# A change to a kernel

A Trainium2 kernel in raw Bass. Each change is traced through the code before it is run; then its result is given, and at the end why.

## The inputs

From the reference program:

~~~python
kernel_name = 'mk_gnn_ffn_d4_gnn_r32_202eb6'
~~~

The reference program's inputs, by name, type and shape:

~~~text
x: float32 [3125, 256]
src: int32 [50000]
dst: int32 [50000]
L0_gnn_W: float32 [256, 256]
L0_gnn_att_src: float32 [4, 64]
L0_gnn_att_dst: float32 [4, 64]
L0_gnn_bias: float32 [256]
L0_ffn_router_w: float32 [8, 256]
L0_ffn_w1: float32 [8, 256, 256]
L0_ffn_b1: float32 [8, 256]
L0_ffn_w2: float32 [8, 256, 256]
L0_ffn_b2: float32 [8, 256]
L1_gnn_W1: float32 [256, 256]
L1_gnn_a1_src: float32 [4, 64]
L1_gnn_a1_dst: float32 [4, 64]
L1_gnn_W2: float32 [256, 256]
L1_gnn_a2_src: float32 [1, 256]
L1_gnn_a2_dst: float32 [1, 256]
L1_ffn_U_i: float32 [256, 256]
L1_ffn_V_i: float32 [256, 256]
L1_ffn_b_i: float32 [256]
L1_ffn_U_f: float32 [256, 256]
L1_ffn_V_f: float32 [256, 256]
L1_ffn_b_f: float32 [256]
L1_ffn_U_c: float32 [256, 256]
L1_ffn_V_c: float32 [256, 256]
L1_ffn_b_c: float32 [256]
L1_ffn_U_o: float32 [256, 256]
L1_ffn_V_o: float32 [256, 256]
L1_ffn_b_o: float32 [256]
L2_gnn_W1: float32 [256, 256]
L2_gnn_b1: float32 [256]
L2_gnn_W2: float32 [256, 256]
L2_gnn_b2: float32 [256]
L2_gnn_W3: float32 [256, 256]
L2_gnn_b3: float32 [256]
L2_ffn_Wr: float32 [256, 8]
L2_ffn_br: float32 [8]
L2_ffn_ln_g: float32 [8, 256]
L2_ffn_ln_b: float32 [8, 256]
L2_ffn_W1: float32 [8, 256, 1024]
L2_ffn_b1: float32 [8, 1024]
L2_ffn_W2: float32 [8, 1024, 256]
L2_ffn_b2: float32 [8, 256]
L3_gnn_W: float32 [256, 256]
L3_ffn_Wg: float32 [256, 8]
L3_ffn_bg: float32 [8]
L3_ffn_W1: float32 [8, 256, 512]
L3_ffn_b1: float32 [8, 512]
L3_ffn_W2: float32 [8, 512, 256]
L3_ffn_b2: float32 [8, 256]
~~~

## The kernel

This version passes the check below. Parts that the changes do not touch are left out, as marked.

~~~python
import concourse.bass as bass
from concourse import mybir
from contextlib import ExitStack, contextmanager
N, E, D = 3125, 50000, 256
P, T = 125, 25
HUGE = 1.0e30
CAP = 3.0e38
TOL = 2.0 ** -18
EPS = 1e-5
W, FOLD, ROWE = 17, 782, 3070
SLOTS = 56
GROUPS = [range(4 * g, min(4 * g + 4, T)) for g in range(7)]
# ... lines 13 to 16 left out
f32, bf16, i32, f16 = mybir.dt.float32, mybir.dt.bfloat16, mybir.dt.int32, mybir.dt.float16
# ... lines 18 to 20 left out
    def by(self, k=1, times=1):
        self.count += k * times
        return self.sem, k
    def at(self, n):
        return self.sem, self.base + n
# ... lines 26 to 29 left out
        self.block, self.given = block, set()
# ... lines 31 to 41 left out
    def sync(self, fn):
        return self.body("sync", self.block.sync, fn)
# ... lines 44 to 48 left out
class Core:
# ... lines 50 to 52 left out
    def sig(self, name, kind=""):
        key = self.way + kind, name
        if key not in self.signals:
            spare = self.spare.setdefault(self.way + kind, [])
            self.signals[key] = spare.pop() if spare else Sig(self.nc.alloc_semaphore(f"{self.way}{kind}_{name}"))
        s = self.signals[key]
        s.base = s.count
        return s
# ... lines 61 to 66 left out
    def softs(self, name, n):
        return [self.sig(f"{name}{i}", "_soft") for i in range(n)]
    @contextmanager
    def block(self):
        with self.nc.Block() as block:
            bodies = Bodies(block)
            yield bodies
            bodies.fill()
    def sigs(self, name, n):
        return [self.sig(f"{name}{i}") for i in range(n)]
    def sb(self, ctx, shape, dt=f32):
        self.tensors += 1
        return ctx.enter_context(self.nc.sbuf_tensor(f"sb{self.tensors}", shape, dt))
    def bank(self, i, n=512, rows=128):
        return self.PS[0:rows, i, 0:n]
def broadcast_row(ap, parts):
    return ap.unsqueeze(0).broadcast_to([parts, ap.shape[0]])
def two_starts(e, out, src, sig):
    for lo, hi in ((0, 112), (112, P)):
        e.dma_start(out[lo:hi], src[lo:hi]).then_inc(*sig.by(16))
def indirect(ap):
    return bass.IndirectOffsetOnAxis(ap, 0)
def iota(e, out, pattern, base=0, up=0):
    return e.iota(out, pattern, base=base, channel_multiplier=up, allow_small_or_imprecise_dtypes=True)
class LayerNorm:
    def __init__(self, k, ctx, src, dst, tag="ln", loaded=None):
        self.loaded = loaded
        self.src, self.dst, self.k = src, dst, k
# ... lines 95 to 103 stand in the diff
        for t in range(T):
            m = e.bn_aggr(self.mv[:, t, :], self.st[:, t, :])
        m.then_inc(*self.stats.by())
# ... lines 107 to 109 left out
        for t in range(T):
            e.tensor_scalar(self.dst[:, t, :], self.src[:, t, :], self.mv[:, t, 0:1], self.rs[:, t, 1:2],
                            ALU.subtract, ALU.mult).then_inc(*self.normed.by())
    def scalar(self, e):
        e.wait_ge(*self.stats.at(2))
        e.activation(self.rs[:, :, 0], self.mv[:, :, 1], ACT.Sqrt,
                     bias=self.k.epsc[0:P, :]).then_inc(*self.root.by())
class Transposed:
    def __init__(self, k, src, XT, normed=None):
        self.k, self.src, self.XT, self.normed = k, src, XT, normed
# ... lines 120 to 136 left out
    def scalar(self, e):
        for g in range(7):
            e.wait_ge(*self.full.at(2 * g + 1))
            out, src = self.piece(g, 0)
            e.activation(out, src, ACT.Copy).then_inc(*self.out[0].by())
    def vector(self, e):
        for g in range(7):
            e.wait_ge(*self.full.at(2 * g + 2))
            out, src = self.piece(g, 1)
            e.tensor_copy(out, src).then_inc(*self.out[1].by())
# ... lines 147 to 149 left out
class RowsGemm:
    def __init__(self, k, turned, w, loaded):
        self.k, self.turned, self.w, self.loaded = k, turned, w, loaded
# ... lines 153 to 158 left out
    def tensor(self, e):
        k = self.k
        e.wait_ge(*self.loaded)
# ... lines 162 to 175 left out
class SmallGemm:
    def __init__(self, k, turned, w, n, bank, free, loaded):
        self.k, self.turned, self.w, self.n, self.b, self.free, self.loaded = k, turned, w, n, bank, free, loaded
        self.full = k.sig("small_full")
    def tensor(self, e):
# ... lines 181 to 184 left out
        e.wait_ge(*self.loaded)
# ... lines 186 to 190 left out
def constants(k):
    nc, step = k.nc, k.sig("const_step")
    with k.block() as block:
        @block.gpsimd
        def _(e):
            e.memset(k.ident[:, :], 0.0).then_inc(*step.by())
            e.wait_ge(*step.at(1))
            e.affine_select(out=k.ident[:, :], in_=k.ident[:, :], compare_op=ALU.not_equal,
                            fill=1.0, base=0, pattern=[[-1, 128]], channel_multiplier=1)
            e.memset(k.ones[:, :], 1.0)
            e.memset(k.epsc[:, :], EPS)
class EdgeTable:
    def __init__(self, k, c):
        self.k, self.flat = k, k.EP.rearrange("r c -> (r c)")
        self.se, self.de = k.sb(c, [P, 400], i32), k.sb(c, [P, 400], i32)
        self.next1, self.next63 = k.sb(c, [P, 400], i32), k.sb(c, [P, 400], i32)
        self.rec = k.sb(c, [P, 400, 4])
        self.sf, self.df = k.sb(c, [P, 400]), k.sb(c, [P, 400])
# ... lines 209 to 219 stand in the diff
            k.sig(s) for s in ("src_in", "dst_in", "next_in", "ends_out", "pad_out", "rec_out"))
        self.numbered, self.gs, self.pad_set, self.next_set, self.rec_set = (
            k.sig(s) for s in ("numbered", "gstep", "pad_set", "next_set", "rec_set"))
# ... lines 223 to 229 stand in the diff
        e.dma_start(self.se[:, :], self.k.a["src"].rearrange("(p c) -> p c", p=P)).then_inc(*self.src_in.by(16))
    def sync_next(self, e):
        dst = self.k.a["dst"]
# ... lines 233 to 253 left out
    def gpsimd(self, e):
        iota(e, self.nodes[:, :], [[P, T]], up=1).then_inc(*self.numbered.by())
        iota(e, self.part[:, :], [[0, 1]], up=1)
        iota(e, self.steps[:, :], [[64, 2 * W]], base=64)
        e.memset(self.edge[:, :], 0.0).then_inc(*self.gs.by())
        e.wait_ge(*self.gs.at(1))
        e.memset(self.edge[:, P - 1:P], 1.0).then_inc(*self.gs.by())
# ... lines 261 to 270 stand in the diff
        e.matmul(k.PS[0:P, 4, 0:P], self.df[:, 399:400].broadcast_to([P, P]), k.ident[0:P, 0:P], start=True,
                 stop=True).then_inc(*self.lasts.by())
# ... lines 273 to 281 stand in the diff
                 stop=True).then_inc(*self.summed.by())
    def vector_first(self, e):
        vs, rec, sf, over = self.vs, self.rec, self.sf, self.over
        e.memset(self.next1[:, :], 1 << 20)
        e.memset(self.next63[:, :], -1).then_inc(*self.next_set.by())
        e.memset(self.pad[:, :], -1.0).then_inc(*self.pad_set.by())
        e.memset(self.tot[:, T:T + 1], float(E))
        e.memset(self.pos[:, T:T + 1], float(E))
        e.wait_ge(*self.dst_in.at(16))
        e.tensor_copy(self.df[:, :], self.de[:, :]).then_inc(*self.floats.by())
# ... lines 292 to 297 left out
        e.tensor_tensor(self.passed[:, :, :], self.k.PS[0:P, 4, 0:P].unsqueeze(1).broadcast_to([P, T, P]),
                        self.nodes[:, :].unsqueeze(2).broadcast_to([P, T, P]), ALU.is_lt).then_inc(*vs.by())
        e.wait_ge(*vs.now())
        e.tensor_reduce(self.row[:, :], self.passed[:, :, :], AX.X, ALU.add).then_inc(*vs.by())
        e.wait_ge(*vs.now())
        e.tensor_scalar(self.row[:, :], self.row[:, :], float(P - 1), None, ALU.min).then_inc(*vs.by())
        e.wait_ge(*vs.now())
        e.tensor_copy(self.rowi[:, :], self.row[:, :]).then_inc(*self.rows_set.by())
        for x in range(3):
            e.tensor_scalar(over[x][:, :], sf[:, :], float(FOLD * (x + 1)), None, ALU.is_ge).then_inc(*vs.by())
        for x in range(3):
            e.wait_ge(*vs.now())
            e.scalar_tensor_tensor(sf[:, :], over[x][:, :], -float(FOLD), sf[:, :], ALU.mult,
# ... lines 311 to 316 left out
        e.scalar_tensor_tensor(sf[:, :], over[1][:, :], 4032.0, sf[:, :], ALU.mult, ALU.add).then_inc(*vs.by())
        e.wait_ge(*vs.now())
        e.scalar_tensor_tensor(rec[:, :, 2], over[2][:, :], 258048.0, sf[:, :], ALU.mult,
                               ALU.add).then_inc(*self.rec_set.by())
# ... lines 321 to 337 stand in the diff
        e.tensor_tensor(over[0][:, :], self.next1[:, :], self.de[:, :], ALU.is_lt)
        e.tensor_tensor(over[1][:, :], self.next63[:, :], self.de[:, :], ALU.is_equal).then_inc(*vs.by())
        e.wait_ge(*vs.now())
        for x in range(2):
            e.tensor_reduce(self.bad[:, x:x + 1], over[x][:, :], AX.X, ALU.max).then_inc(*self.tallied.by())
    def vector_third(self, e):
        k, vs, af, tot = self.k, self.vs, self.af, self.tot
        e.wait_ge(*self.summed.at(1))
        e.tensor_copy(tot[:, 0:T], k.PS[:, 4, 0:T])
        e.tensor_tensor(k.deg[:, :], k.PS[0:P, 4, 128:128 + T], self.pos[:, 0:T], ALU.subtract)
        e.tensor_reduce(self.flags[:, 0:1], k.PS[0:1, 4, 64:66], AX.X, ALU.max)
        e.tensor_scalar(af[:, :], k.PS[:, 4, 0:T], 1.0 / W, -0.55, ALU.mult, ALU.add).then_inc(*vs.by())
        e.wait_ge(*vs.now())
        e.tensor_scalar(af[:, :], af[:, :], 0.0, None, ALU.max).then_inc(*vs.by())
        e.wait_ge(*vs.now())
        e.tensor_copy(k.at[:, :], af[:, :]).then_inc(*vs.by())
        e.wait_ge(*vs.now())
        e.tensor_copy(af[:, :], k.at[:, :]).then_inc(*vs.by())
        e.wait_ge(*vs.now())
        e.scalar_tensor_tensor(self.pos[:, 0:T], af[0:P, :], -float(W), self.pos[:, 0:T], ALU.mult, ALU.add)
# ... lines 358 to 363 left out
        e.tensor_reduce(self.flags[:, 1:2], self.full[:, :], AX.X, ALU.max).then_inc(*vs.by())
# ... lines 365 to 367 left out
        e.tensor_scalar(self.flags[:, 1:2], self.flags[:, 1:2], float(128 * W), None, ALU.is_gt).then_inc(*vs.by())
        e.wait_ge(*vs.now())
        e.tensor_scalar(k.lists[:, :], self.row[:, :], 2.0 * W - 1, None, ALU.min)
        e.tensor_reduce(self.flags[:, 0:1], self.flags[:, :], AX.X, ALU.max).then_inc(*vs.by())
# ... lines 372 to 482 left out
    def sync(self, e, t):
        m = t // 2
        e.wait_ge(*self.neg_made.at(m + 1))
        two_starts(e, self.k.NEG[t], self.mask[:, :], self.neg_out)
        e.wait_ge(*self.cols_out.at(7 * (m + 1)))
        two_starts(e, self.k.ADJ16.rearrange("t p i -> p t i")[:, :, t * P:t * P + P], self.cols[:, :, :],
                   self.adj_out)
# ... lines 490 to 509 left out
            def _(e):
                e.wait_ge(*summed.at(1))
                e.activation(tmp[:, :, 0:2], tmp[:, :, 0:2], ACT.Sqrt).then_inc(*rooted.by())
class Heads:
    def __init__(self, k, ctx, turned, WT, WN, AB, H, C, HA, SD):
        self.k, self.turned, self.H, self.C, self.HA, self.SD = k, turned, H, C, HA, SD
# ... lines 516 to 522 left out
    def sync(self, e):
        for t, ap, s in zip((self.wn[:, :, :], self.ab[:, :, :], self.w[:, :, 0:D]),
                            (self.inputs[1], self.inputs[2], self.inputs[0]),
                            (self.wn_in, self.ab_in, self.w_in)):
            e.dma_start(t, ap.rearrange("(k p) n -> p k n", p=128)).then_inc(*s.by(16))
    def ones(self):
        return self.HA[:, :, 0:self.terms].rearrange("p t (h c) -> p t h c", c=self.C + 1)
    def gpsimd(self, e):
        e.memset(self.ones()[:, :, :, self.C:self.C + 1], 1.0).then_inc(*self.ones_set.by())
# ... lines 532 to 540 left out
    def scalar_first(self, e):
        e.wait_ge(*self.wa_full.at(1))
        src = self.k.PS[:, 7, 0:128].rearrange("p (x n) -> p x n", x=2)[:, :, 0:2 * self.H]
        e.activation(self.w[:, :, D:self.n], src, ACT.Copy).then_inc(*self.wa_out.by())
# ... lines 545 to 571 left out
    def vector(self, e):
        e.wait_ge(*self.out.at(13))
        e.tensor_copy(self.SD[:, :, :], self.HA[:, :, self.terms:self.terms + 2 * self.H]).then_inc(
            *self.terms_out.by())
class ToTable:
    def __init__(self, k, heads):
        self.k, self.heads, self.out = k, heads, k.sig("table_out")
    def sync(self, e):
        h = self.heads
        rows = self.k.HR.rearrange("(t p) c -> p t c", p=P)
        for i0, i1 in ((0, 4), (4, 7), (7, 10), (10, 12), (12, 13)):
            t0, t1 = 2 * i0, min(2 * i1, T)
            e.wait_ge(*h.out.at(i1))
            two_starts(e, rows[:, t0:t1, :], h.HA[:, t0:t1, 0:h.terms + h.H], self.out)
    def sync_end(self, e):
        e.wait_ge(*self.out.now())
def by_edges(k, HA, SD, loops, close, odd):
    nc = k.nc
    with ExitStack() as ctx:
# ... lines 591 to 624 left out
        with k.block() as block:
            @block.gpsimd
            def _(e):
# ... lines 628 to 630 left out
                for i in range(-2, T + 1):
                    if i + 2 < T:
# ... lines 633 to 638 left out
                        e.indirect_dma_start(egs[b % 6][:, :, :].rearrange("p w k -> p (w k)"), None, k.EP,
                                             indirect(k.at[:, b:b + 1])).then_inc(*eg_in[b % 6].by(16))
                    if 0 <= i < T:
# ... lines 642 to 644 left out
                        for w in range(W):
                            e.indirect_dma_start(hgs[i % 4][:, w, :], None, k.HR,
                                                 indirect(ids[i % 3][:, w:w + 1])).then_inc(*hg_in[i % 4].by(16))
# ... lines 648 to 917 left out
        self.k, self.bias = k, bias
# ... lines 919 to 946 left out
        self.H1, self.rec = H1, k.sb(ctx, [P, 4, 1])
# ... lines 948 to 975 left out
def dense_attention(k, HA, SD):
    nc = k.nc
    with ExitStack() as ctx:
# ... lines 979 to 981 left out
        with ExitStack() as c:
            SR = k.sb(c, [P, N])
            negs = [k.sb(c, [P, N], bf16) for _ in range(3)]
            junk = [k.sb(c, [P, N], bf16) for _ in range(2)]
# ... lines 986 to 989 left out
            with k.block() as block:
# ... lines 991 to 1004 left out
                def _(e):
                    to_rows(k, e, None, None, sc[:, :], None, None, 0, terms_set.at(1), turned[0], None, None)
                    to_rows(k, e, None, None, c1[:, :], None, None, 1, terms_set.at(2), turned[1], None, None)
                    to_rows(k, e, None, None, c2[:, :], None, None, 2, terms_set.at(3), turned[2], None, None)
                @block.scalar
                def _(e):
                    for x in range(3):
                        to_rows(k, None, e, None, None, tmps[x], None, x, None, turned[x], copied[x], None)
                @block.vector
                def _(e):
# ... lines 1015 to 1018 left out
                    for b in range(T):
# ... lines 1020 to 1022 left out
                        e.tensor_tensor_reduce(out=junk[b % 2][:, :], in0=SR[:, :], in1=negs[b % 3][:, :], scale=1.0,
                                               scalar=-HUGE, op0=ALU.subtract, op1=ALU.max,
                                               accum_out=M[:, b:b + 1]).then_inc(*neg_used.by())
# ... lines 1026 to 1045 left out
        with k.block() as block:
            @block.sync
            def _(e):
                for R, ROW, sg in ((R1, k.ROWS[1], row_in[0]), (R2, k.ROWS[2], row_in[1])):
                    two_starts(e, R[:, :].rearrange("p (t i) -> p t i", i=P), row_of(ROW), sg)
                for u, (x, j) in enumerate(units):
                    lo, n = span(x)
                    if u >= 5:
                        e.wait_ge(*masked.at(u - 4))
                    two_starts(e, ads[u % 5][:, 0:n], k.ADJ16[j][:, lo:lo + n], ad_in[u % 5])
            @block.scalar
            def _(e):
                e.wait_ge(*row_in[0].at(32))
                for u in range(len(units) + 3):
                    if u < len(units):
# ... lines 1061 to 1064 left out
                        e.activation(work[u % 9][:, 0:n], R1[:, lo:lo + n], ACT.Relu,
                                     bias=s8[:, j:j + 1]).then_inc(*relued.by())
                    if u >= 3:
# ... lines 1068 to 1071 left out
                        e.activation(w[:, 0:n], w[:, 0:n], ACT.Exp, bias=s2[:, j:j + 1]).then_inc(*exped.by())
            @block.vector
            def _(e):
                e.wait_ge(*row_in[1].at(32))
                for u in range(len(units) + 3):
# ... lines 1077 to 1082 left out
                    if u >= 3:
# ... lines 1084 to 1090 left out
                        if j == T - 1:
                            e.wait_ge(*multiplied.at(T * (x + 1)))
                            for n, t in enumerate(sets[x]):
# ... lines 1094 to 1101 left out
                                e.tensor_tensor(k.X[:, t, :], k.X[:, t, :], o[:, :], ALU.add).then_inc(*vs.by())
# ... lines 1103 to 1112 left out
class AnyOrder:
    def __init__(self, k, ctx):
# ... lines 1115 to 1122 left out
        with k.block() as block:
            @block.sync
            def _(e):
                e.dma_start(self.se[:, :], k.a["src"].rearrange("(p c) -> p c", p=P)).then_inc(self.landed, 16)
                e.dma_start(self.de[:, :], k.a["dst"].rearrange("(p c) -> p c", p=P)).then_inc(self.landed, 16)
                e.wait_ge(self.landed, 32)
            @block.gpsimd
            def _(e):
                iota(e, self.ioN[:, :], [[1, N]])
# ... lines 1132 to 1135 left out
    def chunk(self, i, gather, terms):
# ... lines 1137 to 1139 left out
            def _(e):
                e.tensor_copy(self.sidx[:, :], self.se[:, bass.ds(i, 1)])
                e.tensor_copy(self.didx[:, :], self.de[:, bass.ds(i, 1)])
                e.tensor_copy(self.dcol[:, :], self.de[:, bass.ds(i, 1)])
        with k.block() as block:
            @block.vector
            def _(e):
                e.tensor_scalar(self.eq[:, :], self.ioN[:, :], self.dcol[:, 0:1], None, ALU.is_equal)
            @block.gpsimd
            def _(e):
                if gather:
                    e.indirect_dma_start(self.hg[:, :], None, k.HR,
                                         indirect(self.sidx[:, 0:1])).then_inc(self.landed, 16)
                    e.wait_ge(self.landed, 16)
                if terms:
                    e.indirect_dma_start(self.dm[:, :], None, k.DM,
                                         indirect(self.didx[:, 0:1])).then_inc(self.landed, 16)
# ... lines 1157 to 1163 left out
                def _(e):
                    for x, t in enumerate(ts):
                        e.matmul(k.PS[0:P, x, 0:width], self.eq[:, t * P:t * P + P], rows, start=True, stop=True)
            with k.block() as block:
                @block.vector
                def _(e):
                    for x, t in enumerate(ts):
                        e.tensor_tensor(acc[:, t, 0:width], acc[:, t, 0:width], k.PS[0:P, x, 0:width], ALU.add)
# ... lines 1172 to 1175 left out
            def _(e):
                e.memset(deg[:, :], 0.0)
# ... lines 1178 to 1181 left out
    def rows_sum(self, rows, acc):
        nc, k = self.k.nc, self.k
        with k.block() as block:
            @block.vector
            def _(e):
                e.memset(acc[:, :, :], 0.0)
            @block.sync
            def _(e):
                e.dma_start(k.HR.rearrange("(t p) c -> p t c", p=P)[:, :, 0:D], rows[:, :, :]).then_inc(self.landed, 16)
                e.wait_ge(self.landed, 16)
# ... lines 1192 to 1196 left out
    def attention(self, ctx, H, C, HA, SD, loops, acc):
# ... lines 1198 to 1204 left out
            def _(e):
                if loops:
                    e.tensor_copy(M[:, :, :], SD[:, :, 0:H])
                else:
                    e.memset(M[:, :, :], -HUGE)
                e.memset(table[:, :, :], 0.0)
        with nc.Fori(0, 400) as i:
# ... lines 1212 to 1214 left out
                def _(e):
                    e.tensor_copy(val[:, :, :], self.hg[:, 260:260 + H].unsqueeze(2).broadcast_to([P, H, P]))
            with k.block() as block:
                @block.tensor
                def _(e):
                    for h in range(H):
                        e.matmul(k.PS[0:P, 7, h * P:h * P + P], val[:, h, :], k.ident[0:P, 0:P], start=True, stop=True)
                    for t in range(T):
                        e.transpose(k.PS[0:P, t // 4, (t % 4) * P:(t % 4) * P + P],
                                    self.eq[:, t * P:t * P + P], k.ident[0:P, 0:P])
            with k.block() as block:
                @block.vector
                def _(e):
                    e.tensor_copy(sB[:, :, :].rearrange("p h i -> p (h i)"),
                                  k.PS[0:P, 7, 0:H * P]).then_inc(step, 1)
                    for t in range(T):
# ... lines 1231 to 1234 left out
                        e.tensor_tensor(val[:, :, :], sB[:, :, :],
                                        neg[:, :].unsqueeze(1).broadcast_to([P, H, P]), ALU.add).then_inc(step, 1)
                        e.wait_ge(step, 4 * t + 3)
                        e.tensor_reduce(cand[:, :], val[:, :, :], AX.X, ALU.max).then_inc(step, 1)
# ... lines 1239 to 1242 left out
        with k.block() as block:
            @block.vector
            def _(e):
# ... lines 1246 to 1252 left out
                e.tensor_tensor(own[:, :, :], SD[:, :, 0:H], d, ALU.add).then_inc(step, 1)
# ... lines 1254 to 1260 left out
            def _(e):
                if loops:
                    e.activation(own[:, :, :], own[:, :, :], ACT.Exp)
                else:
                    e.nop()
            @block.sync
            def _(e):
                e.dma_start(k.DM.rearrange("(t p) c -> p t c", p=P), table[:, :, :]).then_inc(self.landed, 16)
                e.wait_ge(self.landed, 16)
        with k.block() as block:
            @block.vector
            def _(e):
                for t in range(T):
                    out = acc[:, t, :].rearrange("p (h c) -> p h c", c=wide)
                    if loops:
                        e.tensor_tensor(out, HA[:, t, 0:H * wide].rearrange("p (h c) -> p h c", c=wide), own[:, t, :].unsqueeze(2).broadcast_to([P, H, wide]),
                                        ALU.mult)
                    else:
                        e.memset(out, 0.0)
        self.clear()
        with nc.Fori(0, 400) as i:
            self.chunk(i, True, True)
            with k.block() as block:
                @block.vector
                def _(e):
                    e.tensor_tensor(lg[:, :], self.hg[:, 260:260 + H], self.dm[:, 0:H], ALU.add).then_inc(step, 1)
                    e.wait_ge(step, 1)
                    e.scalar_tensor_tensor(lg[:, :], lg[:, :], 0.2, lg[:, :], ALU.mult, ALU.max).then_inc(step, 1)
                    e.wait_ge(step, 2)
                    e.tensor_tensor(lg[:, :], lg[:, :], self.dm[:, H:2 * H], ALU.subtract)
            with k.block() as block:
                @block.scalar
                def _(e):
                    e.activation(lg[:, :], lg[:, :], ACT.Exp)
            with k.block() as block:
                @block.vector
                def _(e):
                    v = self.hg[:, 0:H * wide].rearrange("p (h c) -> p h c", c=wide)
                    e.tensor_tensor(v, v, lg[:, :].unsqueeze(2).broadcast_to([P, H, wide]), ALU.mult)
            self.add_chunk(acc, self.hg[:, 0:H * wide], H * wide)
            self.clear()
def either(k, listed, any_order):
    nc = k.nc
    for value, fn in ((0, listed), (1, any_order)):
        if fn is None:
            continue
        flag = nc.values_load(k.redo[0:1, 0:1], min_val=0, max_val=1)
        nc.all_engine_barrier(sem_only=True)
        with nc.If(flag == value):
            k.way = ("listed", "unlisted")[value]
# ... lines 1311 to 1325 stand in the diff
                acc = k.sb(c, [P, T, 260])
                slow = AnyOrder(k, c)
                slow.degrees(k.deg)
                slow.attention(c, 4, 64, HA, SD, True, acc)
                close.signals(k)
                close_all(k, close, acc)
        either(k, lambda: by_edges(k, HA, SD, True, close, 0), any_order)
# ... lines 1333 to 1335 left out
        def _(e):
            for t in range(T):
                close.vector_first(e, t, acc[:, t, :].rearrange("p (h c) -> p h c", c=65))
                close.vector_second(e, t)
        @block.scalar
        def _(e):
            for t in range(T):
                close.scalar(e, t)
def attention_layer_two(k, SD, H1):
# ... lines 1345 to 1353 left out
def attention_layer_three(k, HB, SD):
    def any_order():
        with ExitStack() as c:
            acc, rec, o = k.sb(c, [P, T, 257]), k.sb(c, [P, T, 1]), k.sb(c, [P, D])
            slow = AnyOrder(k, c)
            with k.block() as block:
                @block.sync
                def _(e):
                    rows = k.HR.rearrange("(t p) c -> p t c", p=P)
                    e.dma_start(rows[:, :, 0:257], HB[:, :, 0:257]).then_inc(slow.landed, 16)
                    e.dma_start(rows[:, :, 260:261], SD[:, :, 0:1],
                                allow_slow_non_contiguous=True).then_inc(slow.landed, 16)
                    e.wait_ge(slow.landed, 32)
            slow.clear()
            slow.attention(c, 1, 256, HB, SD, False, acc)
            with k.block() as block:
                @block.vector
                def _(e):
# ... lines 1372 to 1374 left out
                    for t in range(T):
                        e.wait_ge(slow.step, 2 + 2 * t)
                        e.tensor_tensor(o[:, :], acc[:, t, 0:256], rec[:, t, :].broadcast_to([P, D]),
                                        ALU.mult).then_inc(slow.step, 1)
                        e.wait_ge(slow.step, 3 + 2 * t)
# ... lines 1380 to 1394 stand in the diff
        table = ToTable(k, heads) if H == 4 else None
        edges = EdgeTable(k, c) if first else None
        with k.block() as block:
            @block.sync
# ... lines 1399 to 1407 stand in the diff
                    table.sync(e)
# ... lines 1409 to 1414 stand in the diff
                if first:
                    edges.gpsimd(e)
                    e.wait_ge(*norm.normed.at(T))
                    e.tensor_tensor(k.X[:, :, :], k.X[:, :, :], src[:, :, :], ALU.add)
            @block.tensor
            def _(e):
                if first:
                    edges.tensor_first(e)
                heads.tensor_first(e)
                turned.tensor(e)
                heads.tensor(e)
                if first:
                    e.wait_ge(*heads.out.at(13))
                    edges.tensor_second(e)
            @block.scalar
            def _(e):
                heads.scalar_first(e)
                if norm:
                    norm.scalar(e)
                turned.scalar(e)
                heads.scalar(e)
# ... lines 1436 to 1448 left out
L, NC = 25, 125
GATES = ((4, 2, 0), (0, 1, 1), (1, 1, 2), (2, 2, 3))
def recurrence(k):
    nc = k.nc
    with ExitStack() as ctx:
# ... lines 1454 to 1462 left out
        df, ft, go_on = k.sb(ctx, [128, 4]), k.sb(ctx, [1, 2]), k.sb(ctx, [1, 1], i32)
        with k.block() as block:
            @block.gpsimd
            def _(e):
                e.memset(H0[:, :, :], 0.0)
                e.memset(C0[:, :, :], 0.0)
                e.memset(go_on[:, :], 1)
# ... lines 1470 to 1480 left out
def sweep(k, XH, XL, id16, HS, V, H0, C0, Cs, Gt, t1, t2, t3, df, ft, go_on):
# ... lines 1482 to 1485 left out
    with k.block() as block:
        @block.tensor
        def _(e):
# ... lines 1489 to 1510 left out
            e.transpose(k.PS[0:1, 7, 0:128], df[:, 2:3], k.ident[:, :]).then_inc(gated, 1)
# ... lines 1512 to 1531 left out
        def _(e):
# ... lines 1533 to 1557 left out
            e.tensor_tensor(df[:, 2:3], df[:, 0:1], df[:, 1:2], ALU.max).then_inc(stepped, 1)
# ... lines 1559 to 1561 left out
            e.tensor_reduce(ft[:, 0:1], k.PS[0:1, 7, 0:128], AX.X, ALU.max).then_inc(stepped, 1)
# ... lines 1563 to 1565 left out
def gate_inputs(k, XH, XL, id16, V):
    nc, a = k.nc, k.a
    with ExitStack() as c:
# ... lines 1569 to 1571 left out
        XN = k.sb(c, [P, T, D])
        raws = [k.sb(c, [128, 500]) for _ in range(3)]
        norm = LayerNorm(k, c, k.X, XN)
# ... lines 1575 to 1585 left out
        with k.block() as block:
# ... lines 1587 to 1609 left out
            def _(e):
# ... lines 1611 to 1613 left out
                for n in range(len(items) + 1):
                    if n < len(items):
# ... lines 1616 to 1620 left out
                        e.activation(raw, k.bank((6 + n) % 8, raw.shape[1]), ACT.Identity,
                                     bias=bg[:, m6:m6 + 1]).then_inc(*biased.by())
# ... lines 1623 to 1640 left out
def recurrence_out(k, HS):
    nc = k.nc
    with ExitStack() as ctx:
        rows = [k.sb(ctx, [128, 2, 2, 5, L]) for _ in range(3)]
# ... lines 1645 to 1668 left out
            def _(e):
                for i, ts in enumerate(PAIRS):
                    x = k.X[:, ts[0]:ts[-1] + 1, :].rearrange("p t d -> p (t d)")
                    e.wait_ge(*full.at(i + 1))
                    e.tensor_tensor(x, x, k.bank(i % 8, len(ts) * D, P), ALU.add).then_inc(*added.by())
class Convolution:
    def __init__(self, k, HS, begin, finish):
        self.k, self.HS, self.begin, self.finish = k, HS, begin, finish
    def scaled(self, ctx, turned, W, dis):
# ... lines 1678 to 1680 left out
        rows = RowsGemm(k, turned, w, w_in.at(16))
        def sync(e):
            e.dma_start(w[:, :, :], W.rearrange("(k p) n -> p k n", p=128)).then_inc(*w_in.by(16))
        def vector(e):
            for i in range(13):
                ts, src = rows.ready(e, i)
                n = len(ts)
                e.tensor_tensor(HS[:, ts[0]:ts[0] + n, :], src.rearrange("p (t d) -> p t d", d=D),
                                dis[:, ts[0]:ts[0] + n].unsqueeze(2).broadcast_to([P, n, D]),
                                ALU.mult).then_inc(*rows.out[i % 2].by())
# ... lines 1691 to 1709 left out
                def _(e):
                    for u, (x, j) in enumerate(units):
                        n = len(sets[x]) * P
                        if u >= 4:
                            e.wait_ge(*multiplied.at(u - 3))
                        two_starts(e, ads[u % 4][:, 0:n], k.ADJ16[j][:, sets[x][0] * P:sets[x][0] * P + n],
                                   ad_in[u % 4])
# ... lines 1717 to 1741 left out
                def _(e):
                    e.wait_ge(*scale_made.at(1))
                    for t0 in range(0, T, 5):
                        e.activation(hi[:, t0:t0 + 5, :], HS[:, t0:t0 + 5, :], ACT.Copy,
                                     scale=sc[:, 0:1]).then_inc(*halved.by())
# ... lines 1747 to 1788 left out
                def _(e):
                    for p, ts in enumerate(PAIRS):
                        self.finish(e, ts, acc[:, ts[0]:ts[-1] + 1, :], 1.0, pair_out, p)
    def products(self):
        either(self.k, self.halves, self.any_order)
def convolutions(k):
    nc, a = k.nc, k.a
    with ExitStack() as ctx:
        Y, XT, HS = k.sb(ctx, [P, T, D]), k.sb(ctx, [128, 2, N]), k.sb(ctx, [P, T, D])
        for layer in (1, 2, 3):
            with ExitStack() as c:
                bias = k.sb(c, [P, D])
                bias_in = k.sig("bias_in")
                norm = LayerNorm(k, c, k.X, Y) if layer == 1 else None
# ... lines 1803 to 1825 left out
                    def _(e):
                        load(e)
                        e.dma_start(bias[:, :], broadcast_row(a[f"L2_gnn_b{layer}"], P)).then_inc(*bias_in.by(16))
                        e.wait_ge(*bias_in.at(16))
                    @block.tensor
                    def _(e):
                        turned.tensor(e)
                        multiply(e)
                    @block.scalar
                    def _(e):
                        if norm:
                            norm.scalar(e)
                        turned.scalar(e)
                    @block.vector
                    def _(e):
                        if norm:
                            norm.vector(e)
                        turned.vector(e)
                        scale(e)
                k.over()
                conv.products()
def last_convolution(k):
    nc, a = k.nc, k.a
    with ExitStack() as c:
        Y, XT, HS = k.sb(c, [P, T, D]), k.sb(c, [128, 2, N]), k.sb(c, [P, T, D])
        outs = [k.sb(c, [P, 2, D]) for _ in range(7)]
        norm = LayerNorm(k, c, k.X, Y)
# ... lines 1853 to 1867 left out
            def _(e):
                load(e)
            @block.tensor
            def _(e):
                turned.tensor(e)
                multiply(e)
            @block.scalar
            def _(e):
                norm.scalar(e)
                turned.scalar(e)
            @block.vector
            def _(e):
                norm.vector(e)
                turned.vector(e)
                scale(e)
        k.over()
        conv.products()
class Keep:
# ... lines 1886 to 1913 left out
    def loaded(self, e):
# ... lines 1915 to 1920 left out
        self.k, self.Wr, self.bias, self.norm = k, Wr, bias, norm
# ... lines 1922 to 1928 left out
    def sync(self, e):
        e.dma_start(self.wr[:, :, :], self.Wr.rearrange("(k p) n -> p k n", p=128)).then_inc(*self.wr_in.by(16))
        if self.bias is not None:
            e.dma_start(self.br[:, :], broadcast_row(self.bias, P)).then_inc(*self.br_in.by(16))
# ... lines 1933 to 1994 left out
class Placed:
# ... lines 1996 to 2002 left out
        self.tot = k.sb(ctx, [128, T, 8])
# ... lines 2004 to 2013 left out
        self.chosen, self.counted = k.sig("chosen"), k.sig("chosen_counted")
# ... lines 2015 to 2038 left out
    def vector(self, e):
# ... lines 2040 to 2077 left out
        for n, O in enumerate((O1, O2)):
# ... lines 2079 to 2081 left out
            e.tensor_reduce(sf[:, n * T:n * T + T], tmp[:, :, :], AX.X, ALU.add).then_inc(*vs.by())
# ... lines 2083 to 2102 left out
        for O, w in ((O1, keep.weight[0]), (O2, keep.weight[1])):
# ... lines 2104 to 2106 left out
            e.tensor_reduce(w[:, :], tmp[:, :, :], AX.X, ALU.add).then_inc(*vs.by())
# ... lines 2108 to 2113 left out
        e.scalar_tensor_tensor(u[:, :], u[:, :], float(P), k.PS[:, 7, 0:SLOTS], ALU.mult, ALU.add).then_inc(*vs.by())
# ... lines 2115 to 2153 left out
def experts(k, keep, hid, scale):
    nc = k.nc
    nh, nb, width, cols = keep.nh, (hid + 511) // 512, keep.width, min(512, hid)
    with ExitStack() as ctx:
# ... lines 2158 to 2160 left out
        rows = [k.sb(ctx, [128, D]) for _ in range(4)]
# ... lines 2162 to 2179 left out
        with k.block() as block:
# ... lines 2181 to 2190 left out
            def _(e):
                for i in range(-3, SLOTS + 3):
                    n = i + 3
                    if n < SLOTS:
                        if n >= 4:
                            e.wait_ge(*row_turned.at(n - 3))
                        e.indirect_dma_start(rows[n % 4][:, :], None, k.XR,
                                             indirect(keep.source[:, n:n + 1])).then_inc(*row_in[n % 4].by(16))
# ... lines 2199 to 2254 left out
            def _(e):
                e.wait_ge(*keep.con_in.at(16))
                for i in range(SLOTS + 3):
                    n = i
                    if n < SLOTS:
# ... lines 2260 to 2269 left out
                        src = k.PS[:, 7 * (n % 2), 0:256]
# ... lines 2271 to 2293 left out
                for n, ts in enumerate(parts):
                    e.wait_ge(*got_in[n % 2].at(64 * (n // 2 + 1)))
                    for x, t in enumerate(ts):
                        for c in range(2):
                            if t > 0 or c > 0:
                                e.wait_ge(*used.now())
                            e.scalar_tensor_tensor(k.X[:, t, :], got[n % 2][:, c, x, :], keep.weight[c][:, t:t + 1],
                                                   k.X[:, t, :], ALU.mult, ALU.add).then_inc(*used.by())
            @block.scalar
            def _(e):
                keep.scalar_late(e)
                for n in range(SLOTS):
# ... lines 2306 to 2309 left out
                    for c in range(nh):
                        m = e.activation(hts[n % 2][:, c, :],
                                         k.PS[:, turn_bank(n) + c // 4, (c % 4) * 128:(c % 4) * 128 + 128], ACT.Gelu,
                                         bias=cons[n % 4][:, c:c + 1])
                    m.then_inc(*h_out.by())
def mixture(k, hid, W1, Wr, bias, norm, b2, CC, W2, residual, twice):
    nc, a = k.nc, k.a
    with ExitStack() as ctx:
        keep = Keep(k, ctx, hid, a[W1], a[W2], a[CC], twice)
        with ExitStack() as c:
            XN = k.sb(c, [P, T, D])
            XT = keep.turned_rows(c)
            first = LayerNorm(k, c, k.X, XN)
# ... lines 2323 to 2328 left out
            with k.block() as block:
                @block.sync
                def _(e):
                    routing.sync(e)
                    rows = k.XR.rearrange("(t p) d -> p t d", p=P)
                    for t0 in range(0, T, 5):
                        e.wait_ge(*last.normed.at(t0 + 5))
                        two_starts(e, rows[:, t0:t0 + 5, :], XN[:, t0:t0 + 5, :], rows_out)
                    e.wait_ge(*rows_out.now())
                @block.gpsimd
                def _(e):
                    routing.gpsimd(e)
                    placed.gpsimd(e)
                    if residual:
                        e.wait_ge(*first.normed.at(T))
                        e.tensor_tensor(k.X[:, :, :], k.X[:, :, :], XN[:, :, :], ALU.add)
                @block.tensor
                def _(e):
                    turned.tensor(e)
                    routing.tensor(e)
                    placed.tensor(e)
                @block.scalar
                def _(e):
                    keep.scalar(e, a[b2])
                    first.scalar(e)
                    turned.scalar(e)
                    if second:
                        second.scalar(e)
                    routing.scalar(e)
# ... lines 2358 to 2369 left out
def program(nc, a):
    k = Core(nc, a)
    with ExitStack() as top:
        k.ADJ16 = nc.dram_tensor("adj16", (T, P, N), f16).ap()
        k.NEG = nc.dram_tensor("neg", (T, P, N), bf16).ap()
        k.ROWS = [nc.dram_tensor(f"rows{i}", (T, P), f32).ap() for i in range(3)]
        k.HR = nc.dram_tensor("features", (N, 264), f32).ap()
# ... lines 2377 to 2379 left out
        k.XR = nc.dram_tensor("rows_x", (N, D), f32).ap()
# ... lines 2381 to 2385 left out
        k.PS = top.enter_context(nc.psum_tensor("ps", [128, 8, 512], f32))
        k.X = k.sb(top, [P, T, D])
        k.ident, k.ones, k.epsc = k.sb(top, [128, 128]), k.sb(top, [128, 128]), k.sb(top, [128, 1])
        k.deg, k.dis0, k.dis1 = (k.sb(top, [P, T]) for _ in range(3))
        k.redo = k.sb(top, [1, 1], i32)
        k.at = k.sb(top, [128, T], i32)
        k.lists = k.sb(top, [P, T], i32)
# ... lines 2393 to 2401 stand in the diff
                True, False)
        with ExitStack() as c0:
            H1 = k.sb(c0, [P, T, D])
            with ExitStack() as c:
# ... lines 2406 to 2416 stand in the diff
        mixture(k, 1024, "L2_ffn_W1", "L2_ffn_Wr", "L2_ffn_br", "plain", "L2_ffn_b2", "L2_ffn_C", "L2_ffn_W2",
                False, True)
        last_convolution(k)
# ... lines 2420 to 2422 left out
        with k.block() as block:
            @block.sync
            def _(e):
                two_starts(e, a["out"].rearrange("(t p) d -> p t d", p=P), k.X[:, :, :], stored)
                e.wait_ge(*stored.at(32))
def laid_out(inputs):
    import numpy as np
    x = {k: np.ascontiguousarray(v) for k, v in inputs.items()}
    out = {k: x[k] for k in (
        "x", "src", "dst", "L0_gnn_W", "L0_gnn_bias", "L0_ffn_w1", "L0_ffn_w2", "L0_ffn_b2",
        "L1_gnn_W1", "L1_gnn_W2", "L2_gnn_W1", "L2_gnn_b1", "L2_gnn_W2", "L2_gnn_b2", "L2_gnn_W3",
# ... lines 2434 to 2446 left out
        block = np.zeros((256, 2 * h), x[s].dtype)
# ... lines 2448 to 2470 left out
~~~

## The check

Each version is built for the chip and then run in the instruction-level simulator with its race detector on. The run must end, and the outputs must be finite and agree with the reference within bounds. A version can fail by a data race, a semaphore race, a deadlock, NaN or inf, wrong values, a read of memory that it has not written, or a refusal by the build. The simulator fills memory that was never written with NaN and refuses most reads of bytes that still belong to an earlier tile.

## Change 1, to the kernel above

~~~diff
--- before.py
+++ after.py
@@ -95,9 +95,9 @@
         self.st, self.mv, self.rs = k.sb(ctx, [P, T, 6]), k.sb(ctx, [P, T, 2]), k.sb(ctx, [P, T, 2])
         self.stats, self.root, self.normed = k.sig(tag + "_stats"), k.sig(tag + "_root"), k.sig(tag + "_normed")
     def vector(self, e):
-        if self.loaded is not None:
-            e.wait_ge(*self.loaded)
         for t in range(T):
+            if self.loaded is not None and t % 5 == 0:
+                e.wait_ge(*self.loaded[t // 5].at(32))
             m = e.bn_stats(self.st[:, t, :], self.src[:, t, :])
         m.then_inc(*self.stats.by())
         e.wait_ge(*self.stats.at(1))
@@ -209,11 +209,11 @@
         self.over = [k.sb(c, [P, 400]) for _ in range(3)]
         self.nodes, self.passed = k.sb(c, [P, T]), k.sb(c, [P, T, P], bf16)
         self.row, self.rowi = k.sb(c, [P, T]), k.sb(c, [P, T], i32)
-        self.found = [k.sb(c, [P, 400], i32) for _ in range(8)]
+        self.found = [k.sb(c, [P, 400], i32) for _ in range(T)]
         self.junk = [k.sb(c, [P, 400], bf16) for _ in range(2)]
         self.pos, self.edge = k.sb(c, [P, T + 1]), k.sb(c, [1, P])
         self.steps, self.begun = k.sb(c, [P, 2 * W]), k.sb(c, [P, T, 2 * W])
-        self.cnt, self.af, self.tot = k.sb(c, [P, T]), k.sb(c, [128, T]), k.sb(c, [128, T + 1])
+        self.af, self.tot = k.sb(c, [128, T]), k.sb(c, [128, T + 1])
         self.part, self.flags = k.sb(c, [128, 1]), k.sb(c, [1, 2])
         self.pad, self.bad, self.full = k.sb(c, [8, 1095]), k.sb(c, [P, 2]), k.sb(c, [1, T])
         self.src_in, self.dst_in, self.next_in, self.ends_out, self.pad_out, self.rec_out = (
@@ -223,7 +223,7 @@
         self.floats, self.lasts, self.rows_set, self.counted, self.tallied, self.summed, self.placed, self.vs = (
             k.sig(s) for s in ("dst_floats", "lasts_spread", "rows_set", "begins_counted", "edges_tallied",
                                "edges_summed", "begins_placed", "vstep"))
-        self.found_in = k.softs("found_in", 8)
+        self.found_in = k.softs("found_in", 5)
     def sync(self, e):
         dst = self.k.a["dst"]
         e.dma_start(self.de[:, :], dst.rearrange("(p c) -> p c", p=P)).then_inc(*self.dst_in.by(16))
@@ -261,10 +261,8 @@
         e.wait_ge(*self.rows_set.at(1))
         rows = self.k.a["dst"].rearrange("(p c) -> p c", p=P)
         for t in range(T):
-            if t >= 8:
-                e.wait_ge(*self.counted.at(t - 7))
-            e.indirect_dma_start(self.found[t % 8][:, :], None, rows,
-                                 indirect(self.rowi[:, t:t + 1])).then_inc(*self.found_in[t % 8].by(16))
+            e.indirect_dma_start(self.found[t][:, :], None, rows,
+                                 indirect(self.rowi[:, t:t + 1])).then_inc(*self.found_in[t // 5].by(16))
     def tensor_first(self, e):
         k = self.k
         e.wait_ge(*self.floats.at(1))
@@ -273,9 +271,9 @@
     def tensor_second(self, e):
         k = self.k
         e.wait_ge(*self.gs.at(2))
-        e.wait_ge(*self.tallied.at(T + 2))
+        e.wait_ge(*self.tallied.at(2))
         e.wait_ge(*self.placed.at(1))
-        e.matmul(k.PS[:, 4, 0:T], k.ones[0:P, :], self.cnt[:, :], start=True, stop=True)
+        e.matmul(k.PS[:, 4, 0:T], k.ones[0:1, :], self.pos[0:1, 0:T], start=True, stop=True)
         e.matmul(k.PS[0:1, 4, 64:66], k.ones[0:P, 0:1], self.bad[:, :], start=True, stop=True)
         e.matmul(k.PS[0:P, 4, 128:128 + T], k.ident[0:P, 1:P + 1], self.pos[:, 0:T], start=True, stop=False)
         e.matmul(k.PS[0:P, 4, 128:128 + T], self.edge[:, :], self.pos[0:1, 1:T + 1], start=False,
@@ -321,17 +319,13 @@
     def vector_second(self, e):
         vs, over = self.vs, self.over
         for t in range(T):
-            e.wait_ge(*self.found_in[t % 8].at(16 * (t // 8 + 1)))
+            if t % 5 == 0:
+                e.wait_ge(*self.found_in[t // 5].at(16 * 5))
             if t >= 2:
                 e.wait_ge(*self.counted.at(t - 1))
-            e.tensor_scalar(self.junk[t % 2][:, :], self.found[t % 8][:, :], self.nodes[:, t:t + 1], 0.0, ALU.is_lt,
+            e.tensor_scalar(self.junk[t % 2][:, :], self.found[t][:, :], self.nodes[:, t:t + 1], 0.0, ALU.is_lt,
                             ALU.add, accum_out=self.pos[:, t:t + 1]).then_inc(*self.counted.by())
         e.wait_ge(*self.counted.at(T))
-        for t in range(T):
-            if t >= 2:
-                e.wait_ge(*self.tallied.at(t - 1))
-            e.tensor_scalar(self.junk[t % 2][:, :], self.df[:, :], float(P * t), 0.0, ALU.is_lt, ALU.add,
-                            accum_out=self.cnt[:, t:t + 1]).then_inc(*self.tallied.by())
         e.scalar_tensor_tensor(self.pos[:, 0:T], self.row[:, :], 400.0, self.pos[:, 0:T], ALU.mult,
                                ALU.add).then_inc(*self.placed.by())
         e.wait_ge(*self.next_in.at(64))
@@ -1311,15 +1305,8 @@
             fn()
             k.over()
             k.way = "main"
-def attention_layer_one(k, HA, SD):
+def attention_layer_one(k, HA, SD, bias):
     with ExitStack() as ctx:
-        bias = k.sb(ctx, [P, D])
-        bias_in = k.sig("bias_in")
-        with k.block() as block:
-            @block.sync
-            def _(e):
-                e.dma_start(bias[:, :], broadcast_row(k.a["L0_gnn_bias"], P)).then_inc(*bias_in.by(16))
-                e.wait_ge(*bias_in.at(16))
         close = CloseFirst(k, ctx, bias)
         def any_order():
             with ExitStack() as c:
@@ -1380,15 +1367,16 @@
                         e.tensor_tensor(k.X[:, t, :], k.X[:, t, :], o[:, :], ALU.add).then_inc(slow.step, 1)
             slow.clear()
     either(k, lambda: dense_attention(k, HB, SD), any_order)
-def gat_stage(k, first, src, WT, WN, AB, H, C, HA, SD):
+def gat_stage(k, bias, src, WT, WN, AB, H, C, HA, SD):
+    first = bias is not None
     nc, a = k.nc, k.a
     with ExitStack() as c:
         XT = k.sb(c, [128, 2, N])
         norm = None
         if src is None:
             XN = k.sb(c, [P, T, D])
-            x_in = k.sig("x_in")
-            norm = LayerNorm(k, c, k.X, XN, loaded=x_in.at(32) if first else None)
+            x_in, bias_in = k.sigs("x_in", 5), k.sig("bias_in")
+            norm = LayerNorm(k, c, k.X, XN, loaded=x_in if first else None)
             src = XN
         turned = Transposed(k, src, XT, norm.normed if norm else None)
         heads = Heads(k, c, turned, a[WT], a[WN], a[AB], H, C, HA, SD)
@@ -1399,9 +1387,13 @@
             def _(e):
                 if first:
                     edges.sync(e)
-                    two_starts(e, k.X[:, :, :], a["x"].rearrange("(t p) d -> p t d", p=P), x_in)
+                heads.sync(e)
+                if first:
+                    rows = a["x"].rearrange("(t p) d -> p t d", p=P)
+                    for t in range(0, T, 5):
+                        two_starts(e, k.X[:, t:t + 5, :], rows[:, t:t + 5, :], x_in[t // 5])
                     edges.sync_next(e)
-                heads.sync(e)
+                    e.dma_start(bias[:, :], broadcast_row(a["L0_gnn_bias"], P)).then_inc(*bias_in.by(16))
                 if first:
                     edges.sync_store(e)
                 if table:
@@ -1409,6 +1401,7 @@
                     table.sync_end(e)
                 if first:
                     edges.sync_end(e)
+                    e.wait_ge(*bias_in.at(16))
             @block.gpsimd
             def _(e):
                 heads.gpsimd(e)
@@ -2393,9 +2386,9 @@
         constants(k)
         k.over()
         with ExitStack() as c:
-            HA, SD = k.sb(c, [P, T, 268]), k.sb(c, [P, T, 8])
-            gat_stage(k, True, None, "L0_gnn_WT", "L0_gnn_W", "L0_gnn_AB", 4, 64, HA, SD)
-            attention_layer_one(k, HA, SD)
+            HA, SD, bias = k.sb(c, [P, T, 268]), k.sb(c, [P, T, 8]), k.sb(c, [P, D])
+            gat_stage(k, bias, None, "L0_gnn_WT", "L0_gnn_W", "L0_gnn_AB", 4, 64, HA, SD)
+            attention_layer_one(k, HA, SD, bias)
         inverse_roots(k)
         k.over()
         mixture(k, 256, "L0_ffn_w1", "L0_ffn_router_wT", None, "probs", "L0_ffn_b2", "L0_ffn_C", "L0_ffn_w2",
@@ -2406,11 +2399,11 @@
                 SD = k.sb(c, [P, T, 8])
                 with ExitStack() as c1:
                     HA = k.sb(c1, [P, T, 268])
-                    gat_stage(k, False, None, "L1_gnn_W1T", "L1_gnn_W1", "L1_gnn_AB1", 4, 64, HA, SD)
+                    gat_stage(k, None, None, "L1_gnn_W1T", "L1_gnn_W1", "L1_gnn_AB1", 4, 64, HA, SD)
                 attention_layer_two(k, SD, H1)
             with ExitStack() as c:
                 HB, SD = k.sb(c, [P, T, 259]), k.sb(c, [P, T, 2])
-                gat_stage(k, False, H1, "L1_gnn_W2T", "L1_gnn_W2", "L1_gnn_AB2", 1, 256, HB, SD)
+                gat_stage(k, None, H1, "L1_gnn_W2T", "L1_gnn_W2", "L1_gnn_AB2", 1, 256, HB, SD)
                 attention_layer_three(k, HB, SD)
         recurrence(k)
         convolutions(k)
~~~

### Trace

**1. The hunks.**
- LayerNorm.vector: one wait on `self.loaded` becomes a wait on `self.loaded[t // 5].at(32)` at t = 0, 5, 10, 15, 20.
- EdgeTable buffers: `found` goes from 8 to T = 25 tiles of [P, 400] i32, and `cnt` is dropped.
- `found_in`: 8 soft signals become 5.
- gpsimd: the `counted` wait goes; `found[t]` is filled on signal t // 5.
- tensor_second: `tallied.at(T + 2)` becomes `at(2)`; the first matmul's operands become `ones[0:1, :]` and `pos[0:1, 0:T]`, output still bank 4, columns 0:T.
- vector_second: waits on `found_in` at 80; the `cnt` loop is removed.
- attention_layer_one: `bias` becomes a parameter; its load block goes.
- gat_stage: `first` derives from `bias`; `x_in` is five signals; `heads.sync` moves up; x loads in five pieces; the bias load and its wait join the sync queue.
- program: `bias` is allocated beside HA and SD; calls follow.

**2. The x load and its waits.** Writers: `two_starts(e, k.X[:, t:t + 5, :], rows[:, t:t + 5, :], x_in[t // 5])` for t = 0, 5, ..., 20. Each call makes two DMAs, partitions 0:112 and 112:125, each `by(16)`. Signal 0 therefore ends at 32 over X tiles 0..4, signal 2 at 32 over tiles 10..14, signal 4 at 32 over tiles 20..24. The reader waits `.at(32)` at t = 0 before tiles 0..4, at t = 10, and at t = 20 before 20..24. Could 32 be met with part of the data missing? No: two DMAs yield 32 only when both are complete, and the Trainium skill states that only the full increment means the data landed. The later `tensor_scalar` reads of X follow all five waits on the same queue. The gpsimd add into `k.X` waits `norm.normed.at(T)`, whose increments come after those waits.

**3. The list against a pair.** `self.loaded[t // 5].at(32)` needs a list of Sig. `x_in` comes from `k.sigs("x_in", 5)`, which returns one. Other constructors shown (gate_inputs, convolutions, last_convolution, mixture) leave `loaded` at None, and gat_stage with `bias` None passes None. With src = H1, `x_in` and `bias_in` are never bound; they are used only under `if first`, and the first call has src None. This holds.

**4. The `found` ring.** The gpsimd queue waits `rows_set.at(1)`, then issues t = 0..24 into `found[0]`..`found[24]`. No slot is reused, so the removed `counted` wait guarded only a reuse that no longer occurs. Signals: t = 0..4 put 5 × 16 = 80 on signal 0; t = 10..14 on signal 2; t = 20..24 on signal 4. The vector waits `at(16 * 5)` at t = 0, 5, ..., 20. Several DMAs share a semaphore, which the Trainium skill warns about for partial counts; 80 is the whole sum, so no mixture of early completions reaches it. Index 24 // 5 = 4 is within five signals.

**5. Junk and `pos`.** The loop still waits `counted.at(t - 1)` for t ≥ 2: at t = 2 one completed instruction, freeing junk[0]; at t = 24, 23 completed. `counted.at(T)` then precedes the in-place update of `pos`. The removed loop held `tallied` waits for its own junk reuse only; nothing after it writes junk in the lines shown. Its reads of `df` go too.

**6. Does `tallied.at(2)` suit?** The remaining increments are the two `tensor_reduce` into `bad`, two in all, from one queue. The matmul reading `bad` needs both. A wait left at 27 would hang; none is printed.

**7. Does `pos[0, t]` replace the count?** `nodes` comes from iota [[P, T]] with up=1, so nodes[0, t] = 125t. `row` is the number of table rows whose last dst is below the node, capped at 124; `pos` = 400·row + entries in that row below the node. For sorted dst that is the number of edges with dst < 125t, exactly what summing `cnt` over partitions gave. t = 0: 0. For a node beyond every edge: 124·400 + 400 = 50000, as before. The matmul has K = 1: stationary [1, 128] of ones, moving [1, 25], so all 128 output rows receive pos[0, t]. Shapes and partition starts (both 0) are legal. Could one fp32 product of up to 50000 lose digits? The third matmul already passes the same `pos` through `ident`, and 50000 is an integer far below 2^24; no loss is visible.

**8. Order of that matmul.** `placed.at(1)` is incremented by the instruction that finishes `pos[:, 0:T]`; the wait stands before the matmul. `vector_third` rewrites `pos` only after `summed.at(1)`, on the last matmul, and the skill says matmuls complete in program order. Bank 4's earlier vector reads of `passed` precede `placed`. `ones` comes from the earlier constants block. `cnt` appears in no other printed line; lines 358 to 363 are left out.

**9. Space.** `found` grows by 17 × 1600 = 27200 bytes. In the first gat_stage: X, ident, ones and small ones about 27.1 KB; HA, SD, bias 28.6 KB; XT 25 KB; XN 25.6 KB; norm 1 KB; heads roughly 4.2 KB as far as printed; edges about 77.8 KB with found at 40000. That is near 189 KB in decimal, against about 213 KB usable. The gap is some 24 KB, beyond the 5 KiB line, though some Heads tensors are unseen.

**10. Sync queue order.** Now: `edges.sync`, `heads.sync` (three DMAs, no wait), ten x starts (no wait), `sync_next` (partly left out), bias load, `sync_store`. Does anything ahead of `sync_next` now depend on it? Nothing moved ahead waits at all, so no cycle arises there. Moving heads' loads earlier is safe: `wn`, `ab` and `w[:, :, 0:D]` have no printed earlier writer, and ScalarE writes `w[:, :, D:n]`, a disjoint part.

**11. Bias.** It is written by one DMA with `bias_in.by(16)`; sync waits `bias_in.at(16)` before the block ends. CloseFirst reads it in later blocks, as it did after the removed block. The tensor lives in the outer `c`, covering gat_stage and attention_layer_one. `bias_in` as a name recurs in convolutions, where `sig` rebases on the count.

**12. The removed block as separation.** It stood between gat_stage and `either`, which loads `k.redo`. gat_stage's own block ends first, and attention_layer_three also enters `either` directly. Lines 1436 to 1448, with whatever closes gat_stage, are left out.

**13. Semaphores.** By signal name, the net change is four more for x and three fewer soft ones; the name `bias_in` existed already. The limit is unlikely to be met here, though the peak is not visible.

**14. Weighing.** No fault was found. The riskiest new access is the matmul's read of `self.pos[0:1, 0:T]` in place of the counted sums, closed by `e.wait_ge(*self.placed.at(1))` and by the meaning of `pos` for sorted dst; next is SBUF space for 25 `found` tiles, which fits by the sum. The forecast is that the version passes.

Verdict before the run: it passes the check (chance of passing: 87 in 100).

### Result

The version passed the check. It also gave the right result on a Trainium2 chip.

## Why change 1 passed

A near version failed with a semaphore race:

~~~text
SemaphoreRace: DVE (I-511) waits for semaphore $107 main_const_step >= 33, which can be met by SP (I-95) (incremented it to 17), SP (I-96) (incremented it to 33) and also by SP (I-103) (incremented it to 145), SP (I-104) (incremented it to 161): on hardware the wait may pass after either.
~~~

From that version to this one:

~~~diff
--- before.py
+++ after.py
@@ -98,5 +98,5 @@
         for t in range(T):
             if self.loaded is not None and t % 5 == 0:
-                e.wait_ge(*self.loaded.at(32 * (t // 5 + 1)))
+                e.wait_ge(*self.loaded[t // 5].at(32))
             m = e.bn_stats(self.st[:, t, :], self.src[:, t, :])
         m.then_inc(*self.stats.by())
@@ -1376,5 +1376,5 @@
         if src is None:
             XN = k.sb(c, [P, T, D])
-            x_in, bias_in = k.sig("x_in"), k.sig("bias_in")
+            x_in, bias_in = k.sigs("x_in", 5), k.sig("bias_in")
             norm = LayerNorm(k, c, k.X, XN, loaded=x_in if first else None)
             src = XN
@@ -1392,5 +1392,5 @@
                     rows = a["x"].rearrange("(t p) d -> p t d", p=P)
                     for t in range(0, T, 5):
-                        two_starts(e, k.X[:, t:t + 5, :], rows[:, t:t + 5, :], x_in)
+                        two_starts(e, k.X[:, t:t + 5, :], rows[:, t:t + 5, :], x_in[t // 5])
                     edges.sync_next(e)
                     e.dma_start(bias[:, :], broadcast_row(a["L0_gnn_bias"], P)).then_inc(*bias_in.by(16))
~~~

The easiest place to break is the x load, now split into five pieces that LayerNorm starts reading before all have landed. Each piece is two DMAs of 16 on `x_in[t // 5]`, and the reader takes `self.loaded[t // 5].at(32)` before its five tiles. Only those two DMAs raise that signal, so 32 above its base means both landed.

The near version put all ten starts on one signal and waited `.at(32 * (t // 5 + 1))`. Its message names one pooled semaphore, `main_const_step`: the wait for 33 is the first piece's 32 above a base of 1 (the base likely left by the one increment of `step` in `constants`). I-95 and I-96 bring it to 17 and 33 in issue order, but I-103 and I-104, the last two of ten starts (1 + 9 × 16 = 145, 1 + 160 = 161), can supply the same increments early. Vector could then read tiles 0..4 unlanded.

The deciding rule is on the Trainium skill's DMA page: starts through the same queue are not ordered in completion, and two DMAs in flight on one semaphore can pass a wait before the earlier has landed. The message applies the same rule. The near version on a chip: not run.

`found_in` still shares one semaphore among five DMAs; it is safe because it waits only for their whole sum, 80.

The trace in hindsight. Step 2 decided it: two DMAs per signal and a wait for their full 32. Step 4 drew the same line for `found_in`, where 5 × 16 = 80 is the whole sum, and cited the skill's warning on shared semaphores; step 2 did not compare against one signal for all ten starts, which is what the near version fails on.

Steps 9 and 13 rested on left-out Heads tensors and an unseen semaphore peak; the accepted build settles both. Steps 8, 10 and 12 touched left-out lines too; the right result, in the simulator and on the chip, settles them, and the new count from `pos` in step 7, for these inputs.

To carry over. When one load is split into pieces that are consumed as they land, check that each partial wait has a semaphore of its own, or that on a shared one every DMA that the wait does not count is ordered after the wait or after the DMAs that it counts.
